# A change to a kernel

A Trainium2 kernel in Tile for eight cores. Each change is traced through the code before it is run; then its result is given, and at the end why.

## The inputs

From the reference program:

~~~python
kernel_name = 'mk_prb_d1_jaxref_r8_c470a9'
~~~

The reference program's inputs, by name, type and shape, before any split over the cores:

~~~text
L0_attn_x: bfloat16 [16, 512, 128]
L0_attn_Wq: bfloat16 [128, 1024]
L0_attn_Wk: bfloat16 [128, 1024]
L0_attn_Wv: bfloat16 [128, 1024]
L0_attn_Wo: bfloat16 [1024, 128]
L0_attn_bo: bfloat16 [128]
L0_attn_rel_pos_bias: bfloat16 [16, 128]
L0_ffn_wqkv: bfloat16 [2, 128, 1536]
L0_ffn_q_scale: bfloat16 [2, 64]
L0_ffn_k_scale: bfloat16 [2, 64]
L0_ffn_wo: bfloat16 [2, 512, 128]
L0_ffn_ln_g: bfloat16 [2, 128]
L0_ffn_ln_b: bfloat16 [2, 128]
L0_ffn_w1: bfloat16 [2, 128, 682]
L0_ffn_b1: bfloat16 [2, 682]
L0_ffn_w2: bfloat16 [2, 341, 128]
L0_ffn_b2: bfloat16 [2, 128]
~~~

## The kernel

This version passes the check below.

~~~python
import numpy as np
import ml_dtypes
from concourse import mybir
import concourse.bass as bass
from concourse.libnrt import PhysicalAddress, get_dma_mask_from_physical, logical_to_physical_core_id
A = mybir.AluOpType
AF = mybir.ActivationFunctionType
BF = mybir.dt.bfloat16
F32 = mybir.dt.float32
NEG = -1e30
RLO, RHI = 1e-30, 1e20
def input_shard_spec():
    return {"L0_attn_x": (("core_a", "core_b", "hbm"), None, None)}
def _consts():
    c = {}
    c["ident"] = np.eye(128)
    c["center"] = np.eye(128) - 1.0 / 128
    c["mean"] = np.full((128, 128), 1.0 / 128)
    r = np.arange(128)[:, None] - 64
    q = np.arange(64)[None, :]
    ok = (r <= q) & (q <= r + 64)
    m = np.where(ok, 0.0, NEG)
    m0 = np.where(ok & (r >= 0), 0.0, NEG)
    c["mask"] = np.concatenate([m0] + [m] * 7, axis=1)
    sel = np.zeros((128, 4, 128))
    for j in range(4):
        for p in range(128):
            for o in range(128):
                if o // 8 == j * 4 + p // 32:
                    sel[p, j, o] = 1.0
    c["sel"] = sel.reshape(128, 512)
    n, dh = 512, 64
    half_idx = np.arange(0, dh, 2, dtype=np.float32)
    inv_freq = (1.0 / 10000.0 ** (half_idx / dh)).astype(np.float32)
    t = np.arange(n, dtype=np.float32)
    fr = t[:, None] * inv_freq[None, :]
    base = (half_idx + 0.4 * dh) / (1.4 * dh)
    power = (t - n // 2) / 32.0
    sc = base[None, :] ** power[:, None]
    cos, sin = np.cos(fr), np.sin(fr)
    for nm, a in (("cq", cos * sc), ("sq", sin * sc), ("ck", cos / sc), ("sk", sin / sc)):
        c[nm] = np.tile(a.T, (4, 1))
    offs, parts, o = {}, [], 0
    for k, v in c.items():
        offs[k] = (o, v.shape[1])
        parts.append(v)
        o += v.shape[1]
    return offs, np.concatenate(parts, axis=1).astype(ml_dtypes.bfloat16)
def _maskq():
    qq = np.arange(64)[:, None]
    r = np.arange(128)[None, :] - 64
    ok = (r <= qq) & (qq <= r + 64)
    m = np.where(ok, 0.0, NEG)
    m0 = np.where(ok & (r >= 0), 0.0, NEG)
    top = np.concatenate([m0, m, m, m], axis=1)
    bot = np.concatenate([m, m, m, m], axis=1)
    return np.concatenate([top, bot], axis=0).astype(ml_dtypes.bfloat16)
def kernel(tc, ins, outs):
    nc = tc.nc
    out = outs[0]
    x = ins["L0_attn_x"]
    offs, cnp = _consts()
    cdram = nc.inline_tensor(cnp, name="kconst")
    mqdram = nc.inline_tensor(_maskq(), name="kmaskq")
    NC = cnp.shape[1]
    SMALL = offs["cq"][0]
    from contextlib import ExitStack
    with ExitStack() as es:
        cp = es.enter_context(tc.sbuf_pool(name="const", bufs=1))
        wp = es.enter_context(tc.sbuf_pool(name="work", bufs=2))
        pA = es.enter_context(tc.psum_pool(name="psA", bufs=4))
        pF = es.enter_context(tc.psum_pool(name="psF", bufs=2))
        cur = [0]
        def atile(shape=(128, 512), dt=F32):
            return pA.tile([*shape], dt, name="a", tag="a")
        def ftile(shape=(128, 512), dt=F32):
            return pF.tile([*shape], dt, name=f"f{cur[0]}", tag=f"f{cur[0]}")
        def nosync(frm, to):
            tc.add_manual_dep(frm, to.name, mybir.DependencyInfo(mybir.DependencyClass.NoSync, mybir.DependencyReason.DATA), reason="table order")
        def act(*a, **k):
            i = nc.scalar.activation(*a, **k)
            ins = getattr(i, "ins", i)
            return ins
        pes = ExitStack()
        pp = pes.enter_context(tc.sbuf_pool(name="pro", bufs=1))
        nc.scalar.preload_act_table_set("natural_log_exp_and_others")
        xt = pp.tile([128, 8, 128], BF, name="xt")
        nc.sync.dma_start(out=xt[:].rearrange("p (b m) c -> p b m c", b=2), in_=x[:, :, :].rearrange("b (p m) c -> p b m c", m=4))
        cs = cp.tile([128, SMALL], BF, name="cs")
        ct = pp.tile([128, NC - SMALL], BF, name="ct")
        nc.scalar.dma_start(out=cs[:, :SMALL], in_=cdram[:, :SMALL])
        def C(k):
            o, n = offs[k]
            return cs[:, o:o + n] if o < SMALL else ct[:, o - SMALL:o - SMALL + n]
        zt = cp.tile([128, 128], BF, name="zt")
        nc.vector.memset(zt[:], 0.0)
        wup = atile()
        for _ in range(9):
            nc.tensor.matmul(wup[:].rearrange("p (k f) -> p k f", k=4), zt[:], zt[:].unsqueeze(1).to_broadcast([128, 4, 128]), start=True, stop=True)
        wraw = []
        wvf = []
        for l in range(2):
            wraw.append(pp.tile([128, 1024], BF, name=f"wraw{l}"))
            wvf.append(cp.tile([128, 512], BF, name=f"wvf{l}"))
        wq = cp.tile([128, 1024], BF, name="wq")
        wk = cp.tile([128, 1024], BF, name="wk")
        wv = cp.tile([128, 1024], BF, name="wv")
        nc.sync.dma_start(out=wraw[0][:], in_=ins["L0_ffn_wqkv"][0, :, 0:1024])
        nc.scalar.dma_start(out=wv[:], in_=ins["L0_attn_Wv"][:, :])
        nc.sync.dma_start(out=wvf[0][:], in_=ins["L0_ffn_wqkv"][0, :, 1024:1536])
        nc.scalar.dma_start(out=wq[:], in_=ins["L0_attn_Wq"][:, :])
        nc.sync.dma_start(out=wk[:], in_=ins["L0_attn_Wk"][:, :])
        nc.sync.dma_start(out=ct[:], in_=cdram[:, SMALL:])
        rows = pp.tile([32, 128], BF, name="rows")
        nc.vector.memset(rows[:], 0.0)
        relb = cp.tile([16, 128], BF, name="relb")
        for ti, nm in enumerate(("L0_ffn_q_scale", "L0_ffn_k_scale")):
            src = ins[nm][:, :].rearrange("l (f d) -> (l f) d", f=2).unsqueeze(1).to_broadcast([4, 4, 32])
            nc.sync.dma_start(out=rows[ti * 4:ti * 4 + 4, :].rearrange("r (h d) -> r h d", h=4), in_=src)
        nc.sync.dma_start(out=rows[8:10, :], in_=ins["L0_ffn_ln_g"][:, :])
        nc.sync.dma_start(out=rows[10:12, :], in_=ins["L0_ffn_ln_b"][:, :])
        nc.sync.dma_start(out=rows[12:14, :], in_=ins["L0_ffn_b2"][:, :])
        b1v = ins["L0_ffn_b1"][:, :].rearrange("l (a j) -> (l a) j", a=2)
        for k, n in enumerate((128, 128, 85)):
            nc.sync.dma_start(out=rows[14 + k * 4:18 + k * 4, 0:n], in_=b1v[:, k * 128:k * 128 + n])
        nc.sync.dma_start(out=relb[:], in_=ins["L0_attn_rel_pos_bias"][:, :])
        nc.sync.dma_start(out=wraw[1][:], in_=ins["L0_ffn_wqkv"][1, :, 0:1024])
        nc.sync.dma_start(out=wvf[1][:], in_=ins["L0_ffn_wqkv"][1, :, 1024:1536])
        w1a = pp.tile([128, 2, 682], BF, name="w1a")
        nc.sync.dma_start(out=w1a[:], in_=ins["L0_ffn_w1"][:, :, :].rearrange("l p c -> p l c"))
        w1s = [w1a[:, 0], w1a[:, 1]]
        wo2, w2s = [], []
        for l in range(2):
            t = cp.tile([128, 4, 128], BF, name=f"wo2{l}")
            nc.sync.dma_start(out=t[:], in_=ins["L0_ffn_wo"][l, :, :].rearrange("(k p) c -> p k c", p=128))
            wo2.append(t)
            t = cp.tile([128, 3, 128], BF, name=f"w2{l}")
            nc.sync.dma_start(out=t[:, 0:2, :], in_=ins["L0_ffn_w2"][l, 0:256, :].rearrange("(k p) c -> p k c", p=128))
            nc.sync.dma_start(out=t[:85, 2, :], in_=ins["L0_ffn_w2"][l, 256:341, :])
            w2s.append(t)
        wo = cp.tile([128, 8, 128], BF, name="wo")
        nc.sync.dma_start(out=wo[:], in_=ins["L0_attn_Wo"][:, :].rearrange("(k p) c -> p k c", p=128))
        bob = cp.tile([128, 2, 128], BF, name="bob")
        nc.sync.dma_start(out=bob[:, 0, :], in_=ins["L0_attn_bo"][:].partition_broadcast(128))
        nc.sync.dma_start(out=bob[:, 1, :], in_=ins["L0_ffn_b2"][1, :].partition_broadcast(128))
        GW = [512, 512]
        gath = [nc.dram_tensor(f"gath{b}", [8, 128, GW[b]], BF) for b in range(2)]
        xcopy = nc.dram_tensor("xcopy", [128, 1024], BF)
        gx = nc.dram_tensor("gx", [8, 128, 1024], BF)
        def zero_gath(b, after):
            flat = gath[b][:, :, :].flatten()
            i = nc.sync.dma_start(out=flat[0:524288].rearrange("(q k f) -> q k f", q=128, f=128), in_=zt[:].unsqueeze(1).to_broadcast([128, 32, 128]))
            nosync(getattr(i, "ins", i), getattr(after, "ins", after))
        ident = C("ident")
        eps5 = cp.tile([128, 1], F32, name="eps5")
        nc.vector.memset(eps5[:], 1e-5)
        eps30 = cp.tile([128, 1], F32, name="eps30")
        nc.vector.memset(eps30[:], 1e-30)
        st = cp.tile([128, 8, 6], F32, name="st")
        mv = cp.tile([128, 8, 2], F32, name="mv")
        lv = cp.tile([128, 8], F32, name="lv")
        rs = cp.tile([128, 8], F32, name="rs")
        xn = pp.tile([128, 8, 128], BF, name="xn")
        xnT = cp.tile([128, 1024], BF, name="xnT")
        hT0 = cp.tile([128, 2, 512], BF, name="hT")
        nc.gpsimd.memset(hT0[64:128, :, 0:1], 0.0)
        def input_norm(b):
            ts = range(b * 4, b * 4 + 4)
            for t in ts:
                nc.vector.bn_stats(out=st[:, t, :], in_=xt[:, t, :])
            for t in ts:
                nc.vector.bn_aggr(out=mv[:, t, :], in_=st[:, t, :])
            act(lv[:, b * 4:b * 4 + 4], mv[:, b * 4:b * 4 + 4, 1], AF.Ln, bias=eps5[:, 0:1])
            act(rs[:, b * 4:b * 4 + 4], lv[:, b * 4:b * 4 + 4], AF.Exp, scale=-0.5)
            for t in ts:
                nc.vector.tensor_scalar(out=xn[:, t, :], in0=xt[:, t, :], scalar1=mv[:, t, 0:1], scalar2=rs[:, t:t + 1],
                                        op0=A.subtract, op1=A.mult)
            xnp = ftile([128, 512], BF)
            for t in ts:
                nc.tensor.transpose(xnp[:, (t - b * 4) * 128:(t - b * 4 + 1) * 128], xn[:, t, :], ident)
            nc.vector.tensor_copy(xnT[:, b * 512:(b + 1) * 512].rearrange("c (p m) -> c p m", m=4), xnp[:].rearrange("c (m p) -> c p m", m=4))
            shift_into(hT0, xnT, b, nc.vector)
        def shift_into(dst, src, b, eng):
            eng.tensor_copy(dst[0:64, b, :], src[0:64, b * 512:(b + 1) * 512])
            eng.tensor_copy(dst[64:128, b, 1:512], src[64:128, b * 512:b * 512 + 511])
        HB = [(0, 128), (128, 128), (256, 85)]
        wqk = []
        tabs = []
        w1p = []
        b1p = []
        for l in range(2):
            wqk.append(cp.tile([128, 2, 2, 2, 128], BF, name=f"wqk{l}"))
            tabs.append(cp.tile([128, 2, 2, 2, 512], BF, name=f"tab{l}"))
        def permute_qk(l):
            for ty in range(2):
                for g in range(2):
                    nc.gpsimd.tensor_copy(
                        wqk[l][:, ty, g].rearrange("p f (h d) -> p f h d", h=4),
                        wraw[l][:, ty * 512 + g * 256:ty * 512 + g * 256 + 256].rearrange("p (h f d) -> p f h d", h=4, f=2))
        def tables(l, eng):
            tt = tabs[l]
            for ty, (cn, sn) in enumerate((("cq", "sq"), ("ck", "sk"))):
                ia, ib = ty * 4 + l * 2, ty * 4 + l * 2 + 1
                for k, nm, v, c in ((0, cn, cv, ia), (0, cn, cv, ib), (1, sn, ncv, ib), (1, sn, cv, ia)):
                    half = 1 if (k == 0) == (c == ib) else 0
                    eng.tensor_scalar(out=tt[:, ty, k, half, :], in0=C(nm), scalar1=v[:, c:c + 1], scalar2=None, op0=A.mult)
        permute_qk(0)
        input_norm(0)
        input_norm(1)
        KP = [cp.tile([128, 2, 2, 576], BF, name=f"KP{b}") for b in range(2)]
        QP = [cp.tile([128, 2, 2, 512], BF, name=f"QP{b}") for b in range(2)]
        VO = [cp.tile([128, 4, 8, 65], BF, name=f"VO{b}") for b in range(2)]
        VE = [cp.tile([128, 4, 8, 65], BF, name=f"VE{b}") for b in range(2)]
        VA = cp.tile([128, 8, 16, 65], BF, name="VA")
        for b in range(2):
            nc.gpsimd.memset(KP[b][:, :, :, 0:64], 0.0)
            nc.gpsimd.memset(VO[b][:, :, :, 64:65], 1.0)
            nc.gpsimd.memset(VE[b][0:64, 0, :, :], 0.0)
        nc.gpsimd.memset(VA[:, :, :, 64:65], 1.0)
        gT2 = cp.tile([128, 3, 2, 512], BF, name="gT")
        rcs = cp.tile([128, 64, 4], F32, name="rcs")
        guard = [False]
        def normalize(o, dst, k):
            rc = rcs[:, k, :].unsqueeze(2)
            nc.vector.reciprocal(rc, o[:, :, 64:65])
            nc.vector.tensor_tensor(out=dst, in0=o[:, :, 0:64], in1=rc.to_broadcast([128, 4, 64]), op=A.mult)
        rnd = {}
        def ffn_qkv(l, b):
            h = hT0[:, b, :]
            XS = {}
            SQS = {}
            for ty in range(2):
                for g in range(2):
                    X = wp.tile([128, 2, 512], BF, name="X", bufs=8)
                    SQ = wp.tile([128, 2, 512], BF, name="SQ", bufs=3)
                    XS[ty, g] = X
                    SQS[ty, g] = SQ
                    for f in range(2):
                        p = ftile()
                        nc.tensor.matmul(p[:], wqk[l][:, ty, g, f, :], h, start=True, stop=True)
                        if f and l == 0 and b == 0:
                            nc.vector.tensor_copy(X[:, f, :], p[:])
                        else:
                            act(X[:, f, :], p[:], AF.Copy)
                    nc.vector.tensor_tensor(out=SQ[:], in0=X[:], in1=X[:], op=A.mult)
                    yield
            pn = ftile()[:]
            i = 0
            for ty in range(2):
                for g in range(2):
                    for f in range(2):
                        nc.tensor.matmul(pn, C("sel")[:, (ty * 2 + g) * 128:(ty * 2 + g + 1) * 128], SQS[ty, g][:, f, :],
                                         start=(i == 0), stop=(i == 7))
                        i += 1
            yield
            act(pn, pn, AF.Ln, bias=eps30[:, 0:1])
            rn = wp.tile([128, 512], BF, name="rn", bufs=2)
            act(rn[:], pn, AF.Exp, scale=-0.5)
            nc.vector.tensor_scalar(out=rn[:], in0=rn[:], scalar1=1e12, scalar2=None, op0=A.min)
            RN = wp.tile([128, 4, 512], BF, name="RN", bufs=1)
            for j in range(4):
                rnd[l, b] = nc.sync.dma_start(out=RN[:, j, :], in_=rn[j * 32:j * 32 + 32:8, :].unsqueeze(1).to_broadcast([4, 32, 512]))
            for m in range(4):
                p = ftile()
                nc.tensor.matmul(p[:], h[:, m * 128:(m + 1) * 128], wvf[l][:], start=True, stop=True)
                act(VO[b][:, m, :, 0:64], p[:].rearrange("p (h d) -> p h d", h=8), AF.Copy)
                yield
            nc.sync.dma_start(out=VE[b][64:128, :], in_=VO[b][0:64, :])
            nc.sync.dma_start(out=VE[b][0:64, 1:4], in_=VO[b][64:128, 0:3])
            for g in range(2):
                for ty in range(2):
                    Xv = XS[ty, g][:]
                    XH = XS[ty, g]
                    eng = nc.gpsimd if g else nc.vector
                    nc.vector.tensor_tensor(out=XH[:], in0=Xv, in1=RN[:, ty * 2 + g:ty * 2 + g + 1, :].to_broadcast([128, 2, 512]), op=A.mult)
                    m1 = wp.tile([128, 2, 512], BF, name="m1", bufs=1)
                    m2 = wp.tile([128, 2, 512], BF, name=f"m2{g}", bufs=1)
                    nc.vector.tensor_tensor(out=m1[:], in0=XH[:], in1=tabs[l][:, ty, 0], op=A.mult)
                    eng.tensor_tensor(out=m2[:], in0=XH[:, ::-1, :], in1=tabs[l][:, ty, 1], op=A.mult)
                    dst = QP[b][:, g] if ty == 0 else KP[b][:, g, :, 64:576]
                    nc.vector.tensor_tensor(out=dst, in0=m1[:], in1=m2[:], op=A.add)
        def ffn_attn(l, b):
            O = wp.tile([128, 4, 512], BF, name="Of", bufs=2)
            Pj = {}
            def sim(g, hp):
                S = [ftile(), ftile()]
                for h in range(2):
                    nc.tensor.matmul(S[h][:], ident, C("mask"), start=True, stop=False)
                for w in range(8):
                    for f in range(2):
                        for hh in range(2):
                            h = hp * 2 + hh
                            nc.tensor.matmul(S[hh][:, w * 64:w * 64 + 64],
                                             KP[b][32 * h:32 * h + 32, g, f, w * 64:w * 64 + 128],
                                             QP[b][32 * h:32 * h + 32, g, f, w * 64:w * 64 + 64],
                                             start=False, stop=(f == 1 and w == 7), tile_position=(32 * h, 0))
                for hh in range(2):
                    P = wp.tile([128, 512], BF, name=f"Pf{b}", bufs=2)
                    act(P[:], S[hh][:], AF.Exp, scale=8.0)
                    Pj[g, hp, hh] = P
            def sim_max(g, hp):
                for hh in range(2):
                    h = hp * 2 + hh
                    S = ftile([128, 4, 128])
                    nc.tensor.matmul(S[:], ident, maskq, start=True, stop=False)
                    for w in range(8):
                        for f in range(2):
                            nc.tensor.matmul(S[(w % 2) * 64:(w % 2) * 64 + 64, w // 2, :],
                                             QP[b][32 * h:32 * h + 32, g, f, w * 64:w * 64 + 64],
                                             KP[b][32 * h:32 * h + 32, g, f, w * 64:w * 64 + 128],
                                             start=False, stop=(f == 1 and w >= 6), tile_position=(32 * h, (w % 2) * 64))
                    mx = wp.tile([128, 4, 1], F32, name="mx", bufs=2)
                    nc.vector.tensor_reduce(out=mx[:, :, 0], in_=S[:], op=A.max, axis=mybir.AxisListType.X)
                    nc.vector.tensor_tensor(out=S[:], in0=S[:], in1=mx[:].to_broadcast([128, 4, 128]), op=A.subtract)
                    E = wp.tile([128, 2, 512], BF, name="SQ", bufs=3)
                    act(E[:, 0, :], S[:].rearrange("p m k -> p (m k)"), AF.Exp, scale=8.0)
                    tp = ftile([128, 512], BF)
                    for m in range(4):
                        nc.tensor.transpose(tp[:, m * 128:(m + 1) * 128], E[:, 0, m * 128:(m + 1) * 128], ident)
                    P = wp.tile([128, 512], BF, name=f"Pf{b}", bufs=2)
                    nc.vector.tensor_copy(P[:], tp[:])
                    Pj[g, hp, hh] = P
            def pv(g, hp):
                for hh in range(2):
                    P = Pj.pop((g, hp, hh))
                    o_ = ftile()
                    nc.tensor.matmul(o_[:], ident, C("mask"), start=True, stop=True)
                    o = o_[:, 0:260].rearrange("p (m d) -> p m d", m=4)
                    hd = g * 4 + hp * 2 + hh
                    for w in range(8):
                        V = VE[b] if w % 2 == 0 else VO[b]
                        nc.tensor.matmul(o[(w % 2) * 64:(w % 2) * 64 + 64, w // 2, :], P[:, w * 64:w * 64 + 64],
                                         V[:, w // 2, hd, :], start=True, stop=True)
                    normalize(o, O[:, :, hd * 64:hd * 64 + 64], 32 + l * 16 + b * 8 + hd)
            js = [(g, hp) for g in range(2) for hp in range(2)]
            for j in js:
                (sim_max if guard[0] else sim)(*j)
                yield
                pv(*j)
                yield
            yield from ffn_o(l, b, O)
        def ffn_o(l, b, O):
            OT = O
            tps = [ftile([128, 2, 512], BF), ftile([128, 2, 512], BF)]
            for k in range(4):
                for m in range(4):
                    nc.tensor.transpose(tps[k // 2][:, k % 2, m * 128:(m + 1) * 128], O[:, m, k * 128:(k + 1) * 128], ident)
            nc.vector.tensor_copy(OT[:, 0:2, :], tps[0][:])
            act(OT[:, 2:4, :], tps[1][:], AF.Copy)
            yield
            y = ftile()[:]
            for k in range(4):
                nc.tensor.matmul(y, wo2[l][:, k, :], OT[:, k, :], start=(k == 0), stop=(k == 3))
            res = xnT if l == 0 else x2T[0]
            nc.vector.tensor_tensor(out=x1[:, b * 512:(b + 1) * 512], in0=y, in1=res[:, b * 512:(b + 1) * 512], op=A.add)
            shift_into(h20, x1, b, nc.vector)
            yield
        h20 = cp.tile([128, 2, 512], BF, name="h2")
        nc.gpsimd.memset(h20[64:128, :, 0:1], 0.0)
        hns = cp.tile([128, 2, 512], BF, name="hns")
        def ffn_ln(l, b):
            hc, va = ftile()[:], ftile()[:]
            nc.tensor.matmul(hc, C("center"), h20[:, b, :], start=True, stop=True)
            sq = wp.tile([128, 512], BF, name="lsq", bufs=1)
            act(sq[:], hc, AF.Square)
            nc.tensor.matmul(va, C("mean"), sq[:], start=True, stop=True)
            act(va, va, AF.Ln, bias=eps5[:, 0:1])
            rstd = wp.tile([128, 512], BF, name="rstd", bufs=1)
            act(rstd[:], va, AF.Exp, scale=-0.5)
            nc.vector.tensor_tensor(out=hns[:, b, :], in0=hc, in1=rstd[:], op=A.mult)
            yield
        def ffn_mlp(l, b):
            gp = None
            for k, (o, n) in enumerate(HB):
                pg = ftile()
                nc.tensor.matmul(pg[:n, :], w1p[l][:, 341 + o:341 + o + n], hns[:, b, :], start=True, stop=True)
                gi = act(gT2[:n, k, b, :], pg[:n, :], AF.Gelu, bias=b1p[l][:n, 3 + k:4 + k])
                if gp is not None:
                    nosync(gi, gp)
                gp = gi
            t = nc.scalar.preload_act_table_set("natural_log_exp_and_others")
            t = getattr(t, "ins", t)
            nosync(t, gi)
            yield
            for k, (o, n) in enumerate(HB):
                pa = ftile()
                nc.tensor.matmul(pa[:n, :], w1p[l][:, o:o + n], hns[:, b, :], start=True, stop=True)
                nc.vector.scalar_tensor_tensor(out=gT2[:n, k, b, :], in0=pa[:n, :], scalar=b1p[l][:n, k:k + 1], in1=gT2[:n, k, b, :],
                                               op0=A.add, op1=A.mult)
            yield
            if l == 0:
                y = ftile()[:]
                for k, (o, n) in enumerate(HB):
                    nc.tensor.matmul(y, w2s[l][:n, k, :], gT2[:n, k, b, :], start=(k == 0), stop=(k == 2))
                nc.vector.scalar_tensor_tensor(out=x2T[0][:, b * 512:(b + 1) * 512], in0=y, scalar=b2f[:, l:l + 1],
                                               in1=x1[:, b * 512:(b + 1) * 512], op0=A.add, op1=A.add)
                shift_into(hT0, x2T[0], b, nc.vector)
                yield
        def attn_v(t):
            for hf in range(2):
                p = atile()
                nc.tensor.matmul(p[:], xnT[:, t * 128:(t + 1) * 128], wv[:, hf * 512:(hf + 1) * 512], start=True, stop=True)
                act(VA[:, t, hf * 8:hf * 8 + 8, 0:64], p[:].rearrange("p (h d) -> p h d", h=8), AF.Copy)
        Ps = {}
        QKs = {}
        def attn_qk(b, pr):
            QK = wp.tile([128, 2, 512], BF, name="QK", bufs=2)
            QKs[b, pr] = QK
            for i, w in enumerate((wq, wk)):
                p = atile()
                nc.tensor.matmul(p[:], w[:, pr * 128:(pr + 1) * 128], xnT[:, b * 512:(b + 1) * 512], start=True, stop=True)
                if i:
                    act(QK[:, i, :], p[:], AF.Copy)
                else:
                    nc.vector.tensor_copy(QK[:, i, :], p[:])
        SEGS = [[(0, 512, 0)], [(1, 384, 0), (3, 128, 384)], [(2, 256, 0)]]
        def attn_s(b, pr, i):
            QK = QKs[b, pr]
            if i == 0:
                Ps[b, pr] = wp.tile([128, 2, 3, 512], BF, name="Pa", bufs=3)
            P = Ps[b, pr]
            S = [atile(), atile()]
            tot = 0
            for kb, n, o in SEGS[i]:
                tot += n
                for h in range(2):
                    nc.tensor.matmul(S[h][:, o:o + n], QK[64 * h:64 * h + 64, 1, kb * 128:(kb + 1) * 128],
                                     QK[64 * h:64 * h + 64, 0, kb * 128:kb * 128 + n], start=True, stop=True)
            for h in range(2):
                act(P[:, h, i, 0:tot], S[h][:, 0:tot], AF.Exp, scale=1.0 / 64)
            eb = EB[:, pr * 2:pr * 2 + 2, ::-1]
            nc.gpsimd.tensor_tensor(out=P[:, :, i, 0:256], in0=P[:, :, i, 0:256], in1=eb, op=A.mult)
            if i == 1:
                nc.gpsimd.tensor_tensor(out=P[:, :, 1, 384:512], in0=P[:, :, 1, 384:512], in1=EB[:, pr * 2:pr * 2 + 2, 255:127:-1], op=A.mult)
        def attn_s_max(b, pr):
            QK = QKs[b, pr]
            P = Ps[b, pr] = wp.tile([128, 2, 3, 512], BF, name="Pa", bufs=3)
            B = wp.tile([128, 2, 512], BF, name="X", bufs=8)
            nc.sync.dma_start(out=B[:], in_=bass.AP(tensor=bscr, offset=pr * 2 * 640, ap=[[1, 128], [640, 2], [1, 512]]))
            for h in range(2):
                for qt in range(4):
                    n = (qt + 1) * 128
                    S = atile()
                    nc.tensor.matmul(S[:, 0:n], QK[64 * h:64 * h + 64, 0, qt * 128:n], QK[64 * h:64 * h + 64, 1, 0:n], start=True, stop=False)
                    nc.tensor.matmul(S[:, 0:n], flip, B[:, h, 512 - n:512], start=False, stop=True)
                    mx = wp.tile([128, 4, 1], F32, name="mx", bufs=2)
                    nc.vector.tensor_reduce(out=mx[:, 0:1, 0], in_=S[:, 0:n], op=A.max, axis=mybir.AxisListType.X)
                    nc.vector.tensor_scalar(out=mx[:, 1, :], in0=mx[:, 0, :], scalar1=-1.0 / 64, scalar2=None, op0=A.mult)
                    E = wp.tile([128, 2, 512], BF, name="SQ", bufs=3)
                    act(E[:, 0, 0:n], S[:, 0:n], AF.Exp, scale=1.0 / 64, bias=mx[:, 1, :])
                    tp = atile([128, 512], BF)
                    for kb in range(qt + 1):
                        nc.tensor.transpose(tp[:, kb * 128:(kb + 1) * 128], E[:, 0, kb * 128:(kb + 1) * 128], ident)
                    for kb in range(qt + 1):
                        dst = P[:, h, kb, (qt - kb) * 128:(qt - kb + 1) * 128] if kb < 3 else P[:, h, 1, 384:512]
                        nc.vector.tensor_copy(dst, tp[:, kb * 128:(kb + 1) * 128])
        OAs = {}
        def attn_pv(b, pr, h):
            P = Ps[b, pr]
            if h == 0:
                OAs[b, pr] = wp.tile([128, 4, 128], BF, name="OA", bufs=2)
            else:
                Ps.pop((b, pr))
            OA = OAs[b, pr]
            o = atile([128, 4, 65])
            hd = pr * 2 + h
            for qt in range(4):
                for kb in range(qt + 1):
                    if kb < 3:
                        lt = P[:, h, kb, (qt - kb) * 128:(qt - kb + 1) * 128]
                    else:
                        lt = P[:, h, 1, 384:512]
                    nc.tensor.matmul(o[:, qt, :], lt, VA[:, b * 4 + kb, hd, :], start=(kb == 0), stop=(kb == qt))
            normalize(o, OA[:, :, h * 64:h * 64 + 64], b * 16 + hd)
        def attn_tp(b, pr):
            OA = OAs.pop((b, pr))
            tp = atile([128, 512], BF)
            for m in range(4):
                nc.tensor.transpose(tp[:, m * 128:(m + 1) * 128], OA[:, m, :], ident)
            nc.vector.tensor_copy(OT0[:, pr, :], tp[:])
        ot = [cp.tile([128, GW[b]], BF, name=f"outt{b}") for b in range(2)]
        def attn_out(b):
            y = atile([128, 4, 128])
            for m in range(4):
                for k in range(8):
                    nc.tensor.matmul(y[:, m, :], OT0[:, k, m::4], wo[:, k, :], start=(k == 0), stop=(k == 7))
            nc.vector.tensor_tensor(out=xb[:, b * 4:b * 4 + 4, :], in0=y[:], in1=xb[:, b * 4:b * 4 + 4, :], op=A.add)
        def final(b):
            y = ftile([128, 4, 128])
            for m in range(4):
                ops = [(gT2[:n, k, b, m::4], w2s[1][:n, k, :]) for k, (o, n) in enumerate(HB)]
                ops += [(x1[:, b * 512 + m:(b + 1) * 512:4], ident)]
                for i, (l_, r_) in enumerate(ops):
                    nc.tensor.matmul(y[:, m, :], l_, r_, start=(i == 0), stop=(i == len(ops) - 1))
            nc.vector.tensor_tensor(out=ot[b][:, 0:512].rearrange("p (m c) -> p m c", m=4), in0=y[:], in1=xb[:, b * 4:b * 4 + 4, :], op=A.add)
        cnt = cp.tile([128, 4], F32, name="cnt")
        cntb = cp.tile([128, 2], BF, name="cntb")
        def in_range(v, lo, hi, acc):
            g = wp.tile([128, 256], BF, name="rng", bufs=1)
            n, p = v.shape[1], v.shape[0]
            nc.vector.tensor_scalar(out=g[0:p, 0:n], in0=v, scalar1=lo, scalar2=None, op0=A.is_ge)
            nc.vector.scalar_tensor_tensor(out=g[0:p, 0:n], in0=v, scalar=hi, in1=g[0:p, 0:n], op0=A.is_le, op1=A.mult)
            nc.vector.tensor_reduce(out=acc, in_=g[0:p, 0:n], op=A.add, axis=mybir.AxisListType.X)
        I32 = mybir.dt.int32
        myfl = cp.tile([1, 1], I32, name="myfl")
        fl = cp.tile([1, 8], I32, name="fl")
        nc.vector.memset(fl[:], 0)
        def check_sums():
            in_range(rcs[:].rearrange("p k m -> p (k m)"), RLO, RHI, cnt[:, 0:1])
            nc.vector.tensor_tensor(out=cntb[:, 0:1], in0=cnt[:, 0:1], in1=cnt[:, 1:2], op=A.add)
            bad = ftile([128, 4])
            nc.tensor.matmul(bad[:, 0:1], C("mean"), cntb[:, 0:1], start=True, stop=True)
            nc.vector.tensor_scalar(out=myfl[:], in0=bad[0:1, 0:1], scalar1=272.0, scalar2=-128.0, op0=A.subtract, op1=A.mult)
        pairs = [(b, pr) for b in range(2) for pr in range(8)]
        outdone = [False, False]
        def attn_units():
            attn_qk(*pairs[0])
            yield
            for t in range(4):
                attn_v(t)
                yield
            for i in range(16 + 2):
                prev = pairs[i - 2] if i >= 2 else None
                if i + 1 < 16:
                    attn_qk(*pairs[i + 1])
                    yield
                if i < 16:
                    attn_s(*pairs[i], 0)
                    yield
                if prev:
                    attn_pv(*prev, 0)
                    yield
                if i < 16:
                    attn_s(*pairs[i], 1)
                    yield
                if prev:
                    attn_pv(*prev, 1)
                    yield
                if i < 16:
                    attn_s(*pairs[i], 2)
                    yield
                if prev:
                    b, pr = prev
                    attn_tp(b, pr)
                    yield
                    if pr == 7:
                        attn_out(b)
                        outdone[b] = True
                        yield
                if 2 <= i < 6:
                    attn_v(4 + i - 2)
                    yield
        def ffn_units(b):
            for l in range(2):
                yield from ffn_qkv(l, b)
                yield from ffn_attn(l, b)
                yield from ffn_ln(l, b)
                yield from ffn_mlp(l, b)
        outv = out[:, :, :].rearrange("(r b) (p m) c -> b r p (m c)", b=2, m=4)
        def gather(cc, b):
            for arm in tc.SwitchCoreId([mybir.EngineType.Pool], n=512):
                node = arm.node_id_4
                phys = [logical_to_physical_core_id(arm.logical - arm.logical % 8 + r, node, trn_type="TRN2") for r in range(8)]
                rank = arm.logical % 8
                to = PhysicalAddress.from_phys(phys[0], node_id=node)
                if b:
                    cc.remote_dma(fl[0:1, rank:rank + 1], myfl[:], remote_sem=cc.sems[2], pid=to.pnc, routing_id=to.rid,
                                  dma_engine_mask=get_dma_mask_from_physical(phys[rank], phys[0]))
                cc.remote_dma(gath[b][rank, :, :], ot[b][:], remote_sem=cc.sems[b], pid=to.pnc, routing_id=to.rid,
                              dma_engine_mask=get_dma_mask_from_physical(phys[rank], phys[0]))
                if b == 0:
                    cc.remote_dma(gx[rank, :, :], xcopy[:, :], remote_sem=cc.sems[b], pid=to.pnc, routing_id=to.rid,
                                  dma_engine_mask=get_dma_mask_from_physical(phys[rank], phys[0]))
                if rank == 0:
                    tot = (2 - b) * sum(bin(get_dma_mask_from_physical(p, phys[0])).count("1") for p in phys)
                    if b:
                        cc.wait_inc(cc.sems[2], tot, acquire=[fl[:]])
                    cc.wait_inc(cc.sems[b], tot, acquire=[gath[b][:, :, :]] + ([] if b else [gx[:, :, :]]))
        def store(b):
            i = nc.sync.dma_start(out=outv[b], in_=gath[b][:, :, 0:512])
            after = rnd[1, 1]
            nosync(getattr(i, "ins", i), getattr(after, "ins", after))
        au, f0, f1 = attn_units(), ffn_units(0), ffn_units(1)
        def steps(g, n=1):
            cur[0] = 1 if g is f1 else 0
            for _ in range(n):
                if next(g, "end") == "end":
                    return False
            return True
        steps(f0, 4)
        cvp = atile([128, 32], BF)
        nc.tensor.transpose(cvp[:], rows[:], ident[0:32, 0:32])
        cv = cp.tile([128, 32], F32, name="cv")
        nc.vector.tensor_copy(cv[:], cvp[:])
        ncv = cp.tile([128, 8], F32, name="ncv")
        nc.vector.tensor_scalar(out=ncv[:], in0=cv[:, 0:8], scalar1=-1.0, scalar2=None, op0=A.mult)
        lnbb = cp.tile([128, 2], BF, name="lnbb")
        nc.vector.tensor_copy(lnbb[:], cv[:, 10:12])
        lngf = cv[:, 8:10]
        b2f = cv[:, 12:14]
        tables(0, nc.vector)
        permute_qk(1)
        tables(1, nc.gpsimd)
        for l in range(2):
            bp = atile([128, 6])
            nc.vector.memset(bp[:], 0.0)
            for ag in range(2):
                for k, (o, n) in enumerate(HB):
                    nc.tensor.matmul(bp[:n, ag * 3 + k:ag * 3 + k + 1], w1s[l][:, ag * 341 + o:ag * 341 + o + n],
                                     lnbb[:, l:l + 1], start=True, stop=True)
            bb = cp.tile([128, 6], F32, name=f"b1p{l}")
            nc.vector.tensor_tensor(out=bb[:].rearrange("p (a k) -> p a k", a=2), in0=bp[:].rearrange("p (a k) -> p a k", a=2), in1=cv[:, 14:26].rearrange("p (k l a) -> p l a k", k=3, l=2)[:, l], op=A.add)
            b1p.append(bb)
            t = cp.tile([128, 682], BF, name=f"w1p{l}")
            nc.vector.tensor_scalar(out=t[:], in0=w1s[l], scalar1=lngf[:, l:l + 1], scalar2=None, op0=A.mult)
            w1p.append(t)
        xb = cp.tile([128, 8, 128], F32, name="xb")
        nc.gpsimd.tensor_tensor(out=bob[:, 0, :], in0=bob[:, 0, :], in1=bob[:, 1, :], op=A.add)
        nc.gpsimd.tensor_tensor(out=xb[:], in0=xt[:], in1=bob[:, 0:1, :].to_broadcast([128, 8, 128]), op=A.add)
        nb0 = cp.tile([16, 1], F32, name="nb0")
        nc.vector.tensor_scalar(out=nb0[:], in0=relb[:, 0:1], scalar1=-1.0 / 64, scalar2=None, op0=A.mult)
        erow = cp.tile([16, 384], BF, name="erow")
        nc.vector.memset(erow[:, 0:128], 1.0)
        nc.vector.memset(erow[:, 256:384], 0.0)
        act(erow[:, 128:256], relb[:], AF.Exp, scale=1.0 / 64, bias=nb0[:, 0:1])
        erow_d = erow[:, 128:256]
        escr = nc.dram_tensor("escr", [16, 384], BF)
        nc.sync.dma_start(out=escr[:, :], in_=erow[:])
        EB = cp.tile([128, 16, 256], BF, name="EB")
        hank = bass.AP(tensor=escr, offset=0, ap=[[1, 128], [384, 16], [1, 256]])
        nc.sync.dma_start(out=EB[:], in_=hank)
        pes.close()
        cp2 = es.enter_context(tc.sbuf_pool(name="const2", bufs=1, reuse_waits="tile"))
        x1 = cp2.tile([128, 1024], BF, name="x1T")
        x1T = [x1, x1]
        x2T = [cp2.tile([128, 1024], BF, name="x2T")]
        OT0 = cp2.tile([128, 8, 512], BF, name="OTA")
        OTA = [OT0, OT0]
        nc.vector.memset(cnt[:], 0.0)
        in_range(erow_d, 1e-8, 1e8, cnt[0:16, 1:2])
        order = [f0] * 5
        order += [f0, f1] * 60
        nf, na = 125, 120
        fi, ai = 4, 0
        alive = {0: True, 1: True}
        for g in order + [f0, f1] * 20:
            which = 0 if g is f0 else 1
            if alive[which]:
                alive[which] = steps(g)
                fi += alive[which]
            while ai * nf < (fi - 10) * na and steps(au):
                ai += 1
        while not outdone[0]:
            steps(au)
        zero_gath(0, rnd[0, 1])
        zero_gath(1, rnd[0, 1])
        i = nc.sync.dma_start(out=xcopy[:, :], in_=x[:, :, :].flatten().rearrange("(p f) -> p f", p=128))
        nosync(getattr(i, "ins", i), rnd[0, 1].ins)
        cur[0] = 0
        final(0)
        with tc.collective(replica_groups=[list(range(8))], shared_outs=[g_[:, :, :] for g_ in gath + [gx]] + [fl[:]], sems=3) as cc:
            cc.wait_entry_barrier(synchronizes=[g_[:, :, :] for g_ in gath + [gx]] + [fl[:]])
            gather(cc, 0)
            store(0)
            while steps(au):
                pass
            cur[0] = 1
            check_sums()
            final(1)
            gather(cc, 1)
            store(1)
        fi32 = cp2.tile([1, 2], I32, name="fi32")
        nc.vector.tensor_reduce(out=fi32[:, 0:1], in_=fl[:], op=A.max, axis=mybir.AxisListType.X)
        nc.vector.tensor_scalar(out=fi32[:, 1:2], in0=fi32[:, 0:1], scalar1=1.0, scalar2=None, op0=A.min)
        redo = nc.values_load(fi32[0:1, 1:2], min_val=0, max_val=1, skip_runtime_bounds_check_because="the value is a count clamped to 1")
        gxb = gx[:, :, :].rearrange("r p f -> (r p f)").rearrange("(b p m c) -> b p m c", b=16, p=128, m=4)
        outb = out[:, :, :].rearrange("b (p m) c -> b p m c", m=4)
        with tc.If(redo > 0, preferred_fallthrough_block=False):
            guard[0] = True
            cur[0] = 0
            maskq = EB[:, 0:2, :].rearrange("p a b -> p (a b)")
            nc.sync.dma_start(out=maskq, in_=mqdram[:, :])
            flip = EB[:, 2, 0:128]
            nc.vector.tensor_copy(flip, ident[:, ::-1])
            brow = wp.tile([128, 2, 512], BF, name="m1", bufs=1)[:].rearrange("p a b -> p (a b)")
            nc.vector.memset(brow[0:16, 512:640], NEG)
            nc.vector.tensor_copy(brow[0:16, 0:384], relb[:, 0:1].to_broadcast([16, 384]))
            nc.vector.tensor_copy(brow[0:16, 384:512], relb[:])
            bscr = nc.dram_tensor("bscr", [16, 640], BF)
            nc.sync.dma_start(out=bscr[:, :], in_=brow[0:16, 0:640])
            with tc.For_i(0, 16, 1) as bi:
                xf_ = wp.tile([128, 2, 512], BF, name="X", bufs=8)
                xf = xf_[:, 0, :].rearrange("p (m c) -> p m c", m=4)
                nf_ = wp.tile([128, 2, 512], BF, name="X", bufs=8)
                nf = nf_[:, 0, :].rearrange("p (m c) -> p m c", m=4)
                nc.sync.dma_start(out=xf, in_=gxb[bass.ds(bi, 1)].rearrange("o p m c -> (o p) m c"))
                nc.gpsimd.tensor_tensor(out=xb[:, 0:4, :], in0=xf, in1=bob[:, 0:1, :].to_broadcast([128, 4, 128]), op=A.add)
                for t in range(4):
                    nc.vector.bn_stats(out=st[:, t, :], in_=xf[:, t, :])
                    nc.vector.bn_aggr(out=mv[:, t, :], in_=st[:, t, :])
                act(lv[:, 0:4], mv[:, 0:4, 1], AF.Ln, bias=eps5[:, 0:1])
                act(rs[:, 0:4], lv[:, 0:4], AF.Exp, scale=-0.5)
                xp = atile([128, 512], BF)
                for t in range(4):
                    nc.vector.tensor_scalar(out=nf[:, t, :], in0=xf[:, t, :], scalar1=mv[:, t, 0:1], scalar2=rs[:, t:t + 1],
                                            op0=A.subtract, op1=A.mult)
                    nc.tensor.transpose(xp[:, t * 128:(t + 1) * 128], nf[:, t, :], ident)
                nc.vector.tensor_copy(xnT[:, 0:512].rearrange("c (p m) -> c p m", m=4), xp[:].rearrange("c (m p) -> c p m", m=4))
                shift_into(hT0, xnT, 0, nc.vector)
                for _ in ffn_units(0):
                    pass
                for t in range(4):
                    attn_v(t)
                for pr in range(8):
                    attn_qk(0, pr)
                    attn_s_max(0, pr)
                    attn_pv(0, pr, 0)
                    attn_pv(0, pr, 1)
                    attn_tp(0, pr)
                attn_out(0)
                final(0)
                nc.sync.dma_start(out=outb[bass.ds(bi, 1)].rearrange("o p m c -> (o p) m c"), in_=ot[0][:].rearrange("p (m c) -> p m c", m=4))
~~~

## The check

Each version is built for the chip and then run in the instruction-level simulator with its race detector on. The run must end, and the outputs must be finite and agree with the reference within bounds. A version can fail by a data race, a semaphore race, a deadlock, NaN or inf, wrong values, a read of memory that it has not written, or a refusal by the build. The simulator fills memory that was never written with NaN and refuses most reads of bytes that still belong to an earlier tile. Tile gives a tile its slot at its first write; tiles of one tag take their slots in the order in which the code first writes them, while other ready work may be reordered; a deadlock over slots is found when the kernel is built.

## Change 1, to the kernel above

~~~diff
--- before.py
+++ after.py
@@ -14,6 +14,7 @@
 def _consts():
     c = {}
     c["ident"] = np.eye(128)
+    c["flip"] = np.eye(128)[::-1]
     c["center"] = np.eye(128) - 1.0 / 128
     c["mean"] = np.full((128, 128), 1.0 / 128)
     r = np.arange(128)[:, None] - 64
@@ -417,7 +418,7 @@
         def attn_s(b, pr, i):
             QK = QKs[b, pr]
             if i == 0:
-                Ps[b, pr] = wp.tile([128, 2, 3, 512], BF, name="Pa", bufs=3)
+                Ps[b, pr] = wp.tile([128, 2, 3, 512], BF, name="Pa", bufs=2)
             P = Ps[b, pr]
             S = [atile(), atile()]
             tot = 0
@@ -425,16 +426,15 @@
                 tot += n
                 for h in range(2):
                     nc.tensor.matmul(S[h][:, o:o + n], QK[64 * h:64 * h + 64, 1, kb * 128:(kb + 1) * 128],
-                                     QK[64 * h:64 * h + 64, 0, kb * 128:kb * 128 + n], start=True, stop=True)
+                                     QK[64 * h:64 * h + 64, 0, kb * 128:kb * 128 + n], start=True, stop=False)
+                for h in range(2):
+                    nb = min(n, 256)
+                    nc.tensor.matmul(S[h][:, o:o + nb], C("flip"), EB[:, pr * 2 + h, 0:nb], start=False, stop=True)
             for h in range(2):
                 act(P[:, h, i, 0:tot], S[h][:, 0:tot], AF.Exp, scale=1.0 / 64)
-            eb = EB[:, pr * 2:pr * 2 + 2, ::-1]
-            nc.gpsimd.tensor_tensor(out=P[:, :, i, 0:256], in0=P[:, :, i, 0:256], in1=eb, op=A.mult)
-            if i == 1:
-                nc.gpsimd.tensor_tensor(out=P[:, :, 1, 384:512], in0=P[:, :, 1, 384:512], in1=EB[:, pr * 2:pr * 2 + 2, 255:127:-1], op=A.mult)
         def attn_s_max(b, pr):
             QK = QKs[b, pr]
-            P = Ps[b, pr] = wp.tile([128, 2, 3, 512], BF, name="Pa", bufs=3)
+            P = Ps[b, pr] = wp.tile([128, 2, 3, 512], BF, name="Pa", bufs=2)
             B = wp.tile([128, 2, 512], BF, name="X", bufs=8)
             nc.sync.dma_start(out=B[:], in_=bass.AP(tensor=bscr, offset=pr * 2 * 640, ap=[[1, 128], [640, 2], [1, 512]]))
             for h in range(2):
@@ -442,7 +442,7 @@
                     n = (qt + 1) * 128
                     S = atile()
                     nc.tensor.matmul(S[:, 0:n], QK[64 * h:64 * h + 64, 0, qt * 128:n], QK[64 * h:64 * h + 64, 1, 0:n], start=True, stop=False)
-                    nc.tensor.matmul(S[:, 0:n], flip, B[:, h, 512 - n:512], start=False, stop=True)
+                    nc.tensor.matmul(S[:, 0:n], C("flip"), B[:, h, 512 - n:512], start=False, stop=True)
                     mx = wp.tile([128, 4, 1], F32, name="mx", bufs=2)
                     nc.vector.tensor_reduce(out=mx[:, 0:1, 0], in_=S[:, 0:n], op=A.max, axis=mybir.AxisListType.X)
                     nc.vector.tensor_scalar(out=mx[:, 1, :], in0=mx[:, 0, :], scalar1=-1.0 / 64, scalar2=None, op0=A.mult)
@@ -519,8 +519,8 @@
             for t in range(4):
                 attn_v(t)
                 yield
-            for i in range(16 + 2):
-                prev = pairs[i - 2] if i >= 2 else None
+            for i in range(16 + 1):
+                prev = pairs[i - 1] if i >= 1 else None
                 if i + 1 < 16:
                     attn_qk(*pairs[i + 1])
                     yield
@@ -618,12 +618,12 @@
         nc.gpsimd.tensor_tensor(out=bob[:, 0, :], in0=bob[:, 0, :], in1=bob[:, 1, :], op=A.add)
         nc.gpsimd.tensor_tensor(out=xb[:], in0=xt[:], in1=bob[:, 0:1, :].to_broadcast([128, 8, 128]), op=A.add)
         nb0 = cp.tile([16, 1], F32, name="nb0")
-        nc.vector.tensor_scalar(out=nb0[:], in0=relb[:, 0:1], scalar1=-1.0 / 64, scalar2=None, op0=A.mult)
+        nc.vector.tensor_scalar(out=nb0[:], in0=relb[:, 0:1], scalar1=-1.0, scalar2=None, op0=A.mult)
         erow = cp.tile([16, 384], BF, name="erow")
-        nc.vector.memset(erow[:, 0:128], 1.0)
-        nc.vector.memset(erow[:, 256:384], 0.0)
-        act(erow[:, 128:256], relb[:], AF.Exp, scale=1.0 / 64, bias=nb0[:, 0:1])
-        erow_d = erow[:, 128:256]
+        nc.vector.memset(erow[:, 0:127], NEG)
+        nc.vector.memset(erow[:, 255:384], 0.0)
+        nc.vector.tensor_scalar(out=erow[:, 127:255], in0=relb[:, ::-1], scalar1=nb0[:, 0:1], scalar2=None, op0=A.add)
+        erow_d = erow[:, 127:255]
         escr = nc.dram_tensor("escr", [16, 384], BF)
         nc.sync.dma_start(out=escr[:, :], in_=erow[:])
         EB = cp.tile([128, 16, 256], BF, name="EB")
@@ -637,7 +637,7 @@
         OT0 = cp2.tile([128, 8, 512], BF, name="OTA")
         OTA = [OT0, OT0]
         nc.vector.memset(cnt[:], 0.0)
-        in_range(erow_d, 1e-8, 1e8, cnt[0:16, 1:2])
+        in_range(erow_d, -64.0, 64.0, cnt[0:16, 1:2])
         order = [f0] * 5
         order += [f0, f1] * 60
         nf, na = 125, 120
@@ -680,8 +680,6 @@
             cur[0] = 0
             maskq = EB[:, 0:2, :].rearrange("p a b -> p (a b)")
             nc.sync.dma_start(out=maskq, in_=mqdram[:, :])
-            flip = EB[:, 2, 0:128]
-            nc.vector.tensor_copy(flip, ident[:, ::-1])
             brow = wp.tile([128, 2, 512], BF, name="m1", bufs=1)[:].rearrange("p a b -> p (a b)")
             nc.vector.memset(brow[0:16, 512:640], NEG)
             nc.vector.tensor_copy(brow[0:16, 0:384], relb[:, 0:1].to_broadcast([16, 384]))
~~~

### Trace

**1. The hunks in order.**
- `_consts`: key `flip`, 128 columns after `ident`; later offsets and `SMALL` shift by 128.
- `attn_s`: tag `Pa` goes from 3 to 2 slots. The QK matmul gets `stop=False`, an added matmul puts `C("flip")` times `EB` into the same `S[h]`, and the two gpsimd multiplies go.
- `attn_s_max`: `Pa` at 2 slots; `C("flip")` replaces the local `flip`.
- `attn_units`: 17 trips, lag 1 instead of 2.
- `nb0`, `erow`, `erow_d`: raw bias differences, shifted by one column.
- `in_range`: bounds -64 and 64.
- The redo branch drops `flip` and its copy.

**2. Constant layout.** `SMALL` becomes 128·4 + 512 + 512 = 1536. `offs["flip"]` is (128, 128), so `C` takes the `cs` branch. `cs` is in `cp`, which outlives `pes.close()`, and its DMA covers `:SMALL`. `ct` still begins at `cq`. `cs` grows 256 B per partition while `Pa` loses one slot of 2·3·512·2 = 6144 B, so the space need shrinks.

**3. What does the added matmul compute?** `flip[k,p]` is 1 at k = 127-p, so it yields `EB[127-p, head, c]`. The Hankel load gives `EB[k,h,c] = escr[h, k+c]`, hence `erow` at 127 + (c-p). Put d = c-p, query minus key inside the block.
- d < 0: index 0..126, `NEG`.
- d = 0: index 127, the first element of `relb[:, ::-1]`, which is `relb[127]`.
- d = 127: index 254, `relb[0]`, minus `relb[0]`, so 0.
- d ≥ 128: index 255 and up, 0.

The old product read index p + 255 - c = 255 - d: `relb[127-d]` for d in 0..127, 1 for d ≥ 128, 0 for negative d. The maps agree. The largest index is 127 + 255 = 382 of 384, inside the row.

**4. Scale.** The old factor was exp((relb - relb0)/64). Now `nb0` is -relb0 with no 1/64, and `act(..., AF.Exp, scale=1.0 / 64)` divides the sum. Masked places hold about -1e30, finite in bf16 and fp32; the exponential gives 0. In the matmul the zeros of `flip` meet finite values, so no NaN arises. Rounding the difference to bf16 is divided by 64 afterwards.

**5. PSUM groups in `attn_s`.** Segment 0: QK writes columns 0:512 with start, bias adds on 0:256. Columns 256:512 have d ≥ 129, where bias is 0. Segment 1: kb=1 writes 0:384, bias adds on 0:256; then kb=3 starts on 384:512. Does this second start spoil kb=1? The Trainium skill says in its PSUM page that the start clears the bits of the whole bank but not the data. Both kb=1 matmuls for that head precede it, and nothing adds to 0:384 later. The kb=3 bias then finds its own 128 columns' bits set and adds. Segment 2: n = nb = 256.

No matmul that writes columns 256:384 carries a stop. The Trainium skill states that the last flag behaves as zero on hardware, so the value read is complete. `sim` also ends a whole-bank group with its stop on one 64-column piece.

**6. Row tiles.** QK for h=0 uses rows 0-63 into `S[0]`, h=1 rows 64-127 into `S[1]`: separate tiles, separate banks. The bias uses all 128 rows, so each bank's next matmul shares array rows with the one before it: rows 0-63 for `S[0]`, 64-127 for `S[1]`. The TensorE page has matmuls start and complete in program order. No pair of disjoint row tiles meets in one bank.

**7. Operands and readiness.** Both new operands are bf16 in SBUF on 128 partitions, at most 256 moving columns. `EB` is loaded before the first `steps(au)`, and Tile tracks the DMA. The removed gpsimd multiplies wrote `P` in place; now `act` is its sole writer in `attn_s`, and the PV matmuls depend on that. Unwritten parts of `P`, segment 2 beyond 256, stay unread: kb=2 uses qt-kb of 0 or 1.

**8. Two `Pa` slots with lag 1.** Trip 0: `Pa` for pair 0. Trip 1: pair 1 takes the second slot, then PV of pair 0 runs. Trip 2: pair 2 needs pair 0's slot, last read by `attn_pv(*prev, 1)` of trip 1, already emitted. Middle trip 9: pair 9 needs pair 7's slot, finished in trip 8. Trip 15 needs pair 13's, finished in trip 14. Trip 16 only drains pair 15. So no allocation waits on a later instruction. Had lag 2 stayed, trip 2 would need pair 0's slot before its PV; `pairs[i - 1]` closes that.

`QK`: `attn_qk` of pair i+1 needs pair i-1's slot, last read in trip i-1. `OA` has one pair in progress against two slots. The `a` banks are each drained by ScalarE or VectorE without needing later TensorE work.

**9. Other loop effects.** `attn_v` for `t` = 4..7 still runs in trips 2..5; batch 1's first PV is trip 9. `attn_out(0)` comes in trip 8 and `attn_tp` of batch 1 first writes `OT0` in trip 9, so nothing overwrites early. The yield count is unchanged, since the same units run; `while not outdone[0]` and `while steps(au)` drain the rest.

**10. Does the guard count still give 272?** `erow_d` is `erow[:, 127:255]`, 128 values on 16 partitions, without the mask entries. 16·128/128 = 16, plus 256 from `rcs`, is 272. A difference beyond 64 would only select the redo path. The bounds fit raw differences.

**11. `erow` writes.** 0:127, 127:255 and 255:384 cover all 384 columns. Column 127 starts at byte 254, a multiple of the bf16 size, which the SBUF alignment rule allows. `relb[:, ::-1]` is a negative free step; the fp32 `nb0` is a legal pointer scalar.

**12. Redo branch.** `attn_s_max` was the only user of `flip`, and `C("flip")` equals `ident[:, ::-1]`. `maskq` overwrites `EB` heads 0 and 1, but `attn_s` is not called there. Its `Pa` slots alternate, each pair's PV finishing before the next pair's.

**13. Forecast.** No fault was found. The riskiest new access is the accumulating bias matmul in segment 1, closed by placing each kb's bias before the next `start=True`; the reduced `Pa` is closed by `prev = pairs[i - 1]`. The version should pass.

Verdict before the run: it passes the check (chance of passing: 88 in 100).

### Result

The version passed the check.

## Why change 1 passed

A near version deadlocked:

~~~text
concourse.bass_interp.DeadlockException: Deadlock detected!
Tile Pa_861 (needed by I-868, InstActivation from kernel.py::82) is waiting for a slot of tag 'Pa' (without tag= or offset=, a tile's tag is its name) of pool 'work' (bufs=2); all of that tag's slots are held by Pa_634, Pa_755.
Tile a_927 (needed by I-928, InstMatmult from kernel.py::473) is waiting for a slot of tag 'a' (without tag= or offset=, a tile's tag is its name) of pool 'psA' (bufs=4); all of that tag's slots are held by a_862, a_863, a_907, a_908.
If the tiles on a line above must be live at the same time, raise bufs= for their tag or give some of them another tag.
[cut]
~~~

From that version to this one:

~~~diff
--- before.py
+++ after.py
@@ -427,5 +427,5 @@
                 for h in range(2):
                     nc.tensor.matmul(S[h][:, o:o + n], QK[64 * h:64 * h + 64, 1, kb * 128:(kb + 1) * 128],
-                                     QK[64 * h:64 * h + 64, 0, kb * 128:kb * 128 + n], start=True, stop=True)
+                                     QK[64 * h:64 * h + 64, 0, kb * 128:kb * 128 + n], start=True, stop=False)
                 for h in range(2):
                     nb = min(n, 256)
@@ -520,6 +520,6 @@
                 attn_v(t)
                 yield
-            for i in range(16 + 2):
-                prev = pairs[i - 2] if i >= 2 else None
+            for i in range(16 + 1):
+                prev = pairs[i - 1] if i >= 1 else None
                 if i + 1 < 16:
                     attn_qk(*pairs[i + 1])
~~~

The risk lies in taking `Pa` to `bufs=2` while each pair's probabilities must survive until both its `attn_pv` calls are done. With `prev = pairs[i - 1] if i >= 1 else None`, pair 2 takes pair 0's slot in trip 2, and pair 0's last reader, `attn_pv(*prev, 1)`, was already emitted in trip 1. Two slots suffice.

The near version kept `pairs[i - 2]`. In trip 2 `Pa_861` found both slots held by `Pa_634` and `Pa_755`, those of pairs 0 and 1. Its first writer is the `act` I-868, which would also drain the first of the score tiles; the other score tiles' `act` calls write the same `Pa` tile. The four `a` banks were held by `a_862`, `a_863`, `a_907`, `a_908`, pair 2's scores from `attn_s(*pairs[i], 0)` and `attn_s(*pairs[i], 1)`. `a_927`, the `o` tile of pair 0's second `attn_pv` (line 473 is the matmul in `attn_pv`), then had no bank. Pair 0's slot frees only after that call, so the cycle closes. The other line that differs changes only the QK matmul's `stop=`, which takes or frees no slot.

The deciding rule comes from the code's order and the message: a tile's slot must be released by work that does not itself wait on that tile. The original kernel kept lag 2 safe with `bufs=3`.

On a chip. No chip run of this version is shown, and a pass in the simulator leaves that open.

The trace in hindsight. Step 8 decided it: it ran the `Pa` slots for trips 0, 1, 2, 9 and 15 and named `pairs[i - 1]` as the closing line. Its remark on lag 2, that trip 2 "would need pair 0's slot before its PV", matches the near version's message, though it leaves out the second half of the cycle, the four `a` banks that keep the second PV from starting. The 1536 columns, 6144 bytes, Hankel indices and 272 recount correctly. The pass settles, in the checker, the slot order and the accumulating bias groups of steps 5 and 8. Whether the redo branch of step 12 was taken is not shown.

To carry over. When a tag's slots are cut in a software-pipelined loop, check that the last reader of the slot to be reused does not itself wait on the slot's next first write, and so that it needs no PSUM bank held by work waiting on that write.
